# A change to a kernel

A Trainium2 kernel in Tile for eight cores. Each change is traced through the code before it is run; then its result is given, and at the end why.

## The inputs

From the reference program:

~~~python
kernel_name = 'mk_xattn_ffn_d1_seqx_r4_0c28ee'
~~~

The reference program's inputs, by name, type and shape, before any split over the cores:

~~~text
x: bfloat16 [8, 256, 256]
ctx_1024: bfloat16 [8, 256, 256]
L0_xattn_Wq: bfloat16 [256, 256]
L0_xattn_bq: bfloat16 [256]
L0_xattn_Wk: bfloat16 [256, 256]
L0_xattn_bk: bfloat16 [256]
L0_xattn_Wv: bfloat16 [256, 256]
L0_xattn_bv: bfloat16 [256]
L0_xattn_Wo: bfloat16 [256, 256]
L0_xattn_bo: bfloat16 [256]
L0_ffn_Wr: bfloat16 [8, 256]
L0_ffn_W1: bfloat16 [8, 1024, 256]
L0_ffn_b1: bfloat16 [8, 1024]
L0_ffn_W2: bfloat16 [8, 256, 1024]
L0_ffn_b2: bfloat16 [8, 256]
~~~

## The kernel

This version passes the check below.

~~~python
from concourse import mybir
from concourse.masks import make_identity
BF = mybir.dt.bfloat16
F32 = mybir.dt.float32
I32 = mybir.dt.int32
U32 = mybir.dt.uint32
A = mybir.AluOpType
AF = mybir.ActivationFunctionType
AX = mybir.AxisListType
E = mybir.EngineType
SAFE2 = 16.0 * 60.0 * 60.0
ALL = ("core_a", "core_b", "hbm")
def input_shard_spec():
    return {"x": (ALL, None, None), "ctx_1024": (ALL, None, None)}
def kernel(tc, ins, outs):
    nc = tc.nc
    out = outs[0]
    x = ins["x"][0]
    ctx = ins["ctx_1024"][0]
    Wq, Wk, Wv, Wo = (ins[f"L0_xattn_W{c}"][:, :] for c in "qkvo")
    bq, bv, bo = (ins[f"L0_xattn_b{c}"] for c in "qvo")
    Wr = ins["L0_ffn_Wr"][:, :]
    W1, b1 = ins["L0_ffn_W1"], ins["L0_ffn_b1"]
    W2, b2 = ins["L0_ffn_W2"], ins["L0_ffn_b2"]
    V, S, G, T = nc.vector, nc.scalar, nc.gpsimd, nc.tensor
    with (
        tc.sbuf_pool(name="const", bufs=1) as cp,
        tc.sbuf_pool(name="work", bufs=2) as wp,
        tc.psum_pool(name="ps", bufs=1) as pp,
        tc.manual_schedule(engines={E.PE, E.Activation, E.DVE, E.Pool}),
    ):
        BUFS = {"t": 3, "m": 1, "o": 1, "h": 2, "y": 1}
        def ps(tag, shape, dt, name):
            return pp.tile(shape, dt, name=name, tag=tag, bufs=BUFS[tag])
        ctxT = cp.tile([128, 2, 256], BF, name="ctxT")
        WvT = cp.tile([128, 2, 256], BF, name="WvT")
        WoT = cp.tile([128, 2, 256], BF, name="WoT")
        W1T = [cp.tile([128, 2, 1024], BF, name=f"W1T{e}") for e in range(8)]
        W2T = [cp.tile([128, 8, 256], BF, name=f"W2T{e}") for e in range(8)]
        xin = [cp.tile([128, 256], BF, name=f"xin{t}") for t in range(2)]
        Wqn = cp.tile([128, 2, 256], BF, name="Wqn")
        Wkn = cp.tile([128, 2, 256], BF, name="Wkn")
        Wrn = cp.tile([8, 256], BF, name="Wrn")
        b1n = cp.tile([64, 128], BF, name="b1n")
        b2n = cp.tile([8, 256], BF, name="b2n")
        bvo = cp.tile([1, 2, 256], BF, name="bvo")
        bpad = cp.tile([1, 16, 32], BF, name="bpad")
        ident = cp.tile([128, 128], BF, name="ident")
        r2 = "(t p) c -> p t c"
        S.dma_start(xin[0][:], x[0:128, :])
        S.dma_start(Wkn[:], Wk.rearrange(r2, p=128))
        S.dma_start(Wqn[:], Wq.rearrange(r2, p=128))
        S.dma_start(xin[1][:], x[128:256, :])
        nc.sync.dma_start_transpose(ctxT[:], ctx)
        nc.sync.dma_start_transpose(WvT[:], Wv)
        nc.sync.dma_start_transpose(WoT[:], Wo)
        for e in range(8):
            nc.sync.dma_start_transpose(W1T[e][:], W1[e])
            nc.sync.dma_start_transpose(W2T[e][:], W2[e])
        wz = cp.tile([128, 256], BF, name="wz")
        V.memset(wz[:], 0.0)
        make_identity(nc, ident[:])
        V.memset(bpad[:, :, 16:32], 0.0)
        G.dma_start(bpad[:, :, 0:16], bq[:].rearrange("(o h d) -> o h d", o=1, d=16))
        iota_i = cp.tile([128, 8], I32, name="iota_i")
        G.iota(iota_i[:], pattern=[[1, 8]], base=0, channel_multiplier=0)
        G.dma_start(bvo[:, 0, :], bv[:].unsqueeze(0))
        G.dma_start(bvo[:, 1, :], bo[:].unsqueeze(0))
        G.dma_start(Wrn[:], Wr)
        G.dma_start(b1n[:], b1[:, :].rearrange("e (t m) -> (e t) m", m=128))
        mhalf = cp.tile([128, 1], F32, name="mhalf")
        V.memset(mhalf[:], -0.5)
        ones = cp.tile([1, 256], BF, name="ones")
        V.memset(ones[:], 1.0)
        WkP = cp.tile([128, 2, 16, 32], BF, name="WkP")
        V.memset(WkP[:, :, :, 16:32], 0.0)
        WqP = cp.tile([128, 2, 16, 32], BF, name="WqP")
        V.memset(WqP[:, :, :, 16:32], 0.0)
        Vaug = cp.tile([128, 2, 16, 17], BF, name="Vaug")
        V.memset(Vaug[:, :, :, 16:17], 1.0)
        colones = cp.tile([128, 1], BF, name="colones")
        V.memset(colones[:], 1.0)
        blk = cp.tile([128, 4], BF, name="blk")
        V.memset(blk[:], 0.0)
        for j in range(4):
            V.memset(blk[32 * j : 32 * j + 32, j : j + 1], 1.0)
        identF = cp.tile([128, 128], F32, name="identF")
        V.tensor_copy(identF[:], ident[:])
        iota8 = cp.tile([128, 8], F32, name="iota8")
        V.tensor_copy(iota8[:], iota_i[:])
        dz = wp.tile([128, 1], F32, name="dz")
        S.copy(dz[:], mhalf[:])
        wu = ps("y", [128, 256], F32, "wu")
        for i in range(18):
            T.matmul(wu[:], wz[:, 0:128], wz[:], start=True, stop=True)
        def pad_tr(nat, nm):
            p = ps("t", [128, 2, 2, 128], BF, "p" + nm)
            for c in range(2):
                for o in range(2):
                    T.transpose(p[:, c, o, :], nat[:, o, c * 128 : c * 128 + 128], ident[:])
            return p
        def pad_copy(p, dst):
            v = [p[:, c].rearrange("p o (h d) -> p (o h) d", d=16) for c in range(2)]
            V.tensor_copy(dst[:, 0, :, 0:16], v[0])
            S.copy(dst[:, 1, :, 0:16], v[1])
        def wslice(w, c, g):
            return w[:, c, 4 * g : 4 * g + 4, :].rearrange("p a b -> p (a b)")
        def q_mm(o, t, g, last=True):
            T.matmul(o, bpad[:, 4 * g : 4 * g + 4, :].rearrange("o a b -> o (a b)"), ones[:, 0:128], start=True, stop=False)
            for c in range(2):
                T.matmul(o, wslice(WqP, c, g), xnT[t][:, c, :], start=False, stop=(last and c == 1))
        def ln_stats(src, nm):
            st = wp.tile([128, 6], F32, name="st" + nm)
            mv = wp.tile([128, 2], F32, name="mv" + nm)
            ve = wp.tile([128, 1], F32, name="ve" + nm)
            rs = wp.tile([128, 1], F32, name="rs" + nm)
            V.bn_stats(st[:], src[:])
            V.bn_aggr(mv[:], st[:])
            V.tensor_scalar(ve[:], mv[:, 1:2], 1e-5, None, op0=A.add)
            G.tensor_tensor(rs[:], ve[:], mhalf[:], op=A.pow)
            return mv, rs
        def ln_apply(dst, src, mv, rs):
            V.tensor_scalar(dst[:], src[:], mv[:, 0:1], rs[:, 0:1], op0=A.subtract, op1=A.mult)
        KT = cp.tile([128, 4, 256], BF, name="KT")
        xnT = [cp.tile([128, 2, 128], BF, name=f"xnT{t}") for t in range(2)]
        QT = [cp.tile([128, 4, 128], BF, name=f"QT{t}") for t in range(2)]
        xn = [cp.tile([128, 256], BF, name=f"xn{t}") for t in range(2)]
        def k_mm(gp):
            kp = ps("h", [128, 2, 256], F32, "kp")
            for i in range(2):
                for c in range(2):
                    T.matmul(kp[:, i, :], wslice(WkP, c, 2 * gp + i), ctxT[:, c, :], start=(c == 0), stop=(c == 1))
            return kp
        def x_tr(t):
            xp = ps("t", [128, 2, 128], BF, "xp")
            for c in range(2):
                T.transpose(xp[:, c, :], xn[t][:, c * 128 : c * 128 + 128], ident[:])
            return xp
        a0 = ln_stats(xin[0], "a0")
        pk = pad_tr(Wkn, "wk")
        pad_copy(pk, WkP)
        pq = pad_tr(Wqn, "wq")
        ln_apply(xn[0], xin[0], *a0)
        xp0 = x_tr(0)
        S.copy(xnT[0][:], xp0[:])
        pad_copy(pq, WqP)
        k0 = k_mm(0)
        V.tensor_copy(KT[:, 0:2, :], k0[:])
        k1 = k_mm(1)
        qp0 = [ps("y", [128, 2, 128], F32, "qp0"), ps("m", [128, 2, 128], F32, "qp1")]
        for gp in range(2):
            for i in range(2):
                q_mm(qp0[gp][:, i, :], 0, 2 * gp + i)
            if gp == 0:
                S.copy(QT[0][:, 0:2, :], qp0[0][:])
        V.tensor_copy(QT[0][:, 2:4, :], qp0[1][:])
        S.copy(KT[:, 2:4, :], k1[:])
        PT = [cp.tile([128, 16, 2, 128], BF, name=f"PT{t}") for t in range(2)]
        Ops = [None, None]
        def st_mm(dst, n, q):
            g0, j = 2 * (n // 4), n % 4
            r = slice(32 * j, 32 * j + 32)
            for i in range(2):
                for k in range(2):
                    T.matmul(dst[:, i, k, :], KT[r, g0 + i, k * 128 : k * 128 + 128], q[r, i, :], start=True, stop=True)
        def st(t, n):
            g0 = 2 * (n // 4)
            tp = ps("t", [128, 2, 2, 128], F32, "tp")
            st_mm(tp, n, QT[t][:, g0 : g0 + 2, :])
            return tp
        def ex(t, n, tp):
            h0 = 8 * (n // 4) + n % 4
            return S.activation(PT[t][:, h0 : h0 + 5 : 4, :, :], tp[:], AF.Exp, scale=0.25)
        def pv(t, n):
            h0 = 8 * (n // 4) + n % 4
            for h in (h0, h0 + 4):
                for k in range(2):
                    T.matmul(Ops[t][:, h, 0:17], PT[t][:, h, k, :], Vaug[:, k, h, :], start=(k == 0), stop=(k == 1))
        def true_max_attention(t):
            negI = wp.tile([128, 128], BF, name="negI")
            V.tensor_scalar(negI[:], ident[:], -1.0, None, op0=A.mult)
            onerow = wp.tile([128, 128], BF, name="onerow")
            V.memset(onerow[:], 1.0)
            stg = wp.tile([128, 4, 128], BF, name="stg")
            V.memset(stg[:], 0.0)
            for gp in range(2):
                g0 = 2 * gp
                for j in range(4):
                    sp = ps("h", [128, 2, 256], F32, "sp")
                    r = slice(32 * j, 32 * j + 32)
                    for i in range(2):
                        T.matmul(sp[:, i, :], QT[t][r, g0 + i, :], KT[r, g0 + i, :], start=True, stop=True)
                    V.tensor_reduce(stg[:, g0 : g0 + 2, 32 * j], sp[:], axis=AX.X, op=A.max)
                mT = ps("y", [128, 2, 128], F32, "mT")
                for i in range(2):
                    T.matmul(mT[:, i, :], stg[:, g0 + i, :], negI[:], start=True, stop=True)
                ms = wp.tile([128, 2, 128], BF, name="ms")
                V.tensor_copy(ms[:], mT[:])
                for j in range(4):
                    tp = ps("m", [128, 2, 2, 128], F32, "tpm")
                    r = slice(32 * j, 32 * j + 32)
                    for i in range(2):
                        for k in range(2):
                            T.matmul(tp[:, i, k, :], KT[r, g0 + i, k * 128 : k * 128 + 128], QT[t][r, g0 + i, :], start=True, stop=False)
                            T.matmul(tp[:, i, k, :], onerow[r, :], ms[r, i, :], start=False, stop=True)
                    ex(t, 4 * gp + j, tp)
                    pv(t, 4 * gp + j)
        tps = {}
        for n in range(2):
            tps[0, n] = st(0, n)
            ex(0, n, tps[0, n])
        a1 = ln_stats(xin[1], "a1")
        for k in range(2):
            vp = ps("h", [128, 256], F32, "vp")
            for c in range(2):
                T.matmul(vp[:], ctxT[:, c, k * 128 : k * 128 + 128], WvT[:, c, :], start=(c == 0), stop=(c == 1))
            V.tensor_copy(Vaug[:, k, :, 0:16], vp[:].rearrange("p (h d) -> p h d", d=16))
        tps[0, 2] = st(0, 2)
        ex(0, 2, tps[0, 2])
        ln_apply(xn[1], xin[1], *a1)
        Ops[0] = ps("o", [128, 16, 32], F32, "Ops0")
        pv(0, 0)
        tps[0, 3] = st(0, 3)
        ex(0, 3, tps[0, 3])
        xp1 = ps("m", [128, 2, 128], BF, "xp1")
        for c in range(2):
            T.transpose(xp1[:, c, :], xn[1][:, c * 128 : c * 128 + 128], ident[:])
        V.tensor_copy(xnT[1][:], xp1[:])
        KS = wp.tile([128, 4, 256], BF, name="KS")
        V.tensor_tensor(KS[:], KT[:], KT[:], op=A.mult)
        pv(0, 1)
        tps[0, 4] = st(0, 4)
        ex(0, 4, tps[0, 4])
        qp1 = ps("y", [128, 4, 128], F32, "qpB")
        for g in range(4):
            q_mm(qp1[:, g, :], 1, g)
        V.tensor_copy(QT[1][:], qp1[:])
        QS = [wp.tile([128, 4, 128], BF, name=f"QS{t}") for t in range(2)]
        for t in range(2):
            V.tensor_tensor(QS[t][:], QT[t][:], QT[t][:], op=A.mult)
        pv(0, 2)
        tps[0, 5] = st(0, 5)
        ex(0, 5, tps[0, 5])
        nrm = ps("m", [128, 4, 4, 4], F32, "nrm")
        for g in range(4):
            for k in range(2):
                T.matmul(nrm[:, k, g, :], KS[:, g, k * 128 : k * 128 + 128], blk[:], start=True, stop=True)
        for t in range(2):
            for g in range(4):
                T.matmul(nrm[:, 2 + t, g, :], QS[t][:, g, :], blk[:], start=True, stop=True)
        nm = wp.tile([128, 2], F32, name="nm")
        V.tensor_reduce(nm[:], nrm[:].rearrange("p (a b) g j -> p a (b g j)", a=2), axis=AX.X, op=A.max)
        pv(0, 3)
        tps[0, 6] = st(0, 6)
        ex(0, 6, tps[0, 6])
        nt = ps("m", [1, 2, 128], F32, "nt")
        for i in range(2):
            T.matmul(nt[:, i, :], nm[:, i : i + 1], identF[:], start=True, stop=True)
        n2 = wp.tile([1, 2], F32, name="n2")
        V.tensor_reduce(n2[:], nt[:], axis=AX.X, op=A.max)
        bnd = wp.tile([1, 1], F32, name="bnd")
        V.tensor_tensor(bnd[:], n2[:, 0:1], n2[:, 1:2], op=A.mult)
        flag = wp.tile([1, 1], I32, name="flag")
        V.tensor_scalar(flag[:], bnd[:], SAFE2, None, op0=A.is_gt)
        pv(0, 4)
        tps[0, 7] = st(0, 7)
        ex(0, 7, tps[0, 7])
        boX = cp.tile([1, 256], BF, name="boX")
        WrT = cp.tile([128, 2, 8], F32, name="WrT")
        b1T = cp.tile([128, 64], F32, name="b1T")
        cps = ps("h", [128, 2], F32, "cps")
        for c in range(2):
            T.matmul(cps[:, c : c + 1], bvo[:, 0, c * 128 : c * 128 + 128], ones[:, 0:1], start=True, stop=True)
        colb = wp.tile([128, 2], BF, name="colb")
        V.tensor_copy(colb[:], cps[:])
        wrp = ps("h", [128, 2, 8], BF, "wrp")
        for c in range(2):
            T.transpose(wrp[:, c, :], Wrn[:, c * 128 : c * 128 + 128], ident[0:8, 0:8])
        V.tensor_copy(WrT[:], wrp[:])
        b1p = ps("m", [128, 64], BF, "b1p")
        T.transpose(b1p[:], b1n[:], ident[0:64, 0:64])
        V.tensor_copy(b1T[:], b1p[:])
        G.dma_start(b2n[:], b2[:, :])
        pv(0, 5)
        tps[1, 0] = st(1, 0)
        bop = ps("h", [1, 256], F32, "bop")
        T.matmul(bop[:], colb[:, 0:1], WoT[:, 0, :], start=True, stop=False)
        T.matmul(bop[:], colb[:, 1:2], WoT[:, 1, :], start=False, stop=False)
        T.matmul(bop[:], ones[:, 0:1], bvo[:, 1, :], start=False, stop=True)
        V.tensor_copy(boX[:], bop[:])
        pv(0, 6)
        tps[1, 1] = st(1, 1)
        pv(0, 7)
        tps[1, 2] = st(1, 2)
        unsafe = nc.values_load(flag[0:1, 0:1], min_val=0, max_val=1, engines=[E.PE, E.DVE, E.Activation])
        with tc.If(unsafe != 0):
            true_max_attention(0)
        x1 = [cp.tile([128, 256], F32, name=f"x1{t}") for t in range(2)]
        x2 = [cp.tile([128, 256], F32, name=f"x2{t}") for t in range(2)]
        x2T = [cp.tile([128, 2, 128], BF, name=f"x2T{t}") for t in range(2)]
        x2F = [cp.tile([128, 2, 128], F32, name=f"x2F{t}") for t in range(2)]
        wgt = [cp.tile([128, 8], F32, name=f"wgt{t}") for t in range(2)]
        acc = [cp.tile([128, 256], F32, name=f"acc{t}") for t in range(2)]
        OT = [cp.tile([128, 2, 128], BF, name=f"OT{t}") for t in range(2)]
        On = [cp.tile([128, 256], BF, name=f"On{t}") for t in range(2)]
        def tail_norm(t):
            rec = wp.tile([128, 16], F32, name="rec")
            V.reciprocal(rec[:], Ops[t][:, :, 16])
            V.tensor_tensor(
                On[t][:].rearrange("p (h d) -> p h d", d=16),
                Ops[t][:, :, 0:16],
                rec[:].unsqueeze(2).to_broadcast([128, 16, 16]),
                op=A.mult,
            )
        def tail_tr(t):
            op_ = ps("m", [128, 2, 128], BF, "op_")
            for c in range(2):
                T.transpose(op_[:, c, :], On[t][:, c * 128 : c * 128 + 128], ident[:])
            V.tensor_copy(OT[t][:], op_[:])
        def tail_wo(t):
            xo = ps("m", [128, 256], F32, "xo")
            T.matmul(xo[:], ones[:, 0:128], boX[:], start=True, stop=False)
            for c in range(2):
                T.matmul(xo[:], OT[t][:, c, :], WoT[:, c, :], start=False, stop=(c == 1))
            V.tensor_tensor(x1[t][:], xo[:], xin[t][:], op=A.add)
            return ln_stats(x1[t], f"b{t}")
        def tail_x2(t):
            xp = ps("m", [128, 2, 128], F32, "xp2")
            for c in range(2):
                T.transpose(xp[:, c, :], x2[t][:, c * 128 : c * 128 + 128], identF[:])
            V.tensor_copy(x2T[t][:], xp[:])
            V.tensor_copy(x2F[t][:], xp[:])
        def route_a(t):
            lg = ps("m", [128, 8], F32, "lg")
            for c in range(2):
                T.matmul(lg[:], x2F[t][:, c, :], WrT[:, c, :], start=(c == 0), stop=(c == 1))
            sc = wp.tile([128, 8], F32, name="sc")
            m8 = wp.tile([128, 8], F32, name="m8")
            i8 = wp.tile([128, 8], U32, name="i8")
            V.tensor_copy(sc[:], lg[:])
            V.max(m8[:], sc[:])
            V.max_index(i8[:], m8[:], sc[:])
            d = wp.tile([128, 1], F32, name="d")
            V.tensor_tensor(d[:], m8[:, 1:2], m8[:, 0:1], op=A.subtract)
            fi = wp.tile([128, 2], F32, name="fi")
            V.tensor_copy(fi[:], i8[:, 0:2])
            return d, fi
        def route_b(t, d, fi):
            th = wp.tile([128, 1], F32, name="th")
            S.activation(th[:], d[:], AF.Tanh, scale=0.5)
            w12 = wp.tile([128, 2], F32, name="w12")
            V.tensor_scalar(w12[:, 0:1], th[:], -0.5, 0.5, op0=A.mult, op1=A.add)
            V.tensor_scalar(w12[:, 1:2], th[:], 0.5, 0.5, op0=A.mult, op1=A.add)
            oh = wp.tile([128, 2, 8], F32, name="oh")
            for k in range(2):
                V.tensor_scalar(oh[:, k, :], iota8[:], fi[:, k : k + 1], w12[:, k : k + 1], op0=A.is_equal, op1=A.mult)
            V.tensor_tensor(wgt[t][:], oh[:, 0, :], oh[:, 1, :], op=A.add)
            wgb = wp.tile([128, 8], BF, name=f"wgb{t}")
            V.tensor_copy(wgb[:], wgt[t][:])
            return wgb
        def route_c(t, wgb):
            wTp = ps("m", [8, 128], BF, "wTp")
            T.transpose(wTp[:], wgb[:], ident[:])
            wT = wp.tile([8, 128], BF, name="wT")
            V.tensor_copy(wT[:], wTp[:])
            return wT
        def route_d(t, wT):
            b2p = ps("m", [128, 256], F32, "b2p")
            T.matmul(b2p[:], wT[:], b2n[:], start=True, stop=True)
            V.tensor_tensor(acc[t][:], b2p[:], x1[t][:], op=A.add)
        def s1(n):
            tps[1, n] = st(1, n)
        def e1(n):
            ex(1, n, tps[1, n])
        tail_norm(0)
        e1(0)
        s1(3)
        e1(1)
        Ops[1] = ps("o", [128, 16, 32], F32, "Ops1")
        tail_tr(0)
        pv(1, 0)
        s1(4)
        e1(2)
        bq0 = tail_wo(0)
        pv(1, 1)
        s1(5)
        e1(3)
        pv(1, 2)
        s1(6)
        e1(4)
        pv(1, 3)
        s1(7)
        e1(5)
        e1(6)
        e1(7)
        for n in range(4, 8):
            pv(1, n)
        ln_apply(x2[0], x1[0], *bq0)
        with tc.If(unsafe != 0):
            true_max_attention(1)
        fin = [cp.tile([128, 256], BF, name=f"fin{t}") for t in range(2)]
        warm = wp.tile([128, 1], F32, name="warm")
        S.activation(warm[:], mhalf[:], AF.Gelu)
        def w1_half(t, e, hT, half):
            ph = ps("h", [128, 4, 128], F32, "ph")
            for i in range(4):
                m = 4 * half + i
                for c in range(2):
                    T.matmul(ph[:, i, :], W1T[e][:, c, m * 128 : m * 128 + 128], x2T[t][:, c, :], start=(c == 0), stop=(c == 1))
            if half == 0:
                for i in range(4):
                    S.activation(hT[:, i, :], ph[:, i, :], AF.Gelu, bias=b1T[:, e * 8 + i : e * 8 + i + 1])
            else:
                hb = wp.tile([128, 4, 128], F32, name="hb")
                V.tensor_tensor(hb[:], ph[:], b1T[:, e * 8 + 4 : e * 8 + 8].unsqueeze(2).to_broadcast([128, 4, 128]), op=A.add)
                S.activation(hT[:, 4:8, :], hb[:], AF.Gelu)
        def w2_mm(t, e, hT):
            py = ps("y", [128, 256], F32, "py")
            for m in range(8):
                T.matmul(py[:], hT[:, m, :], W2T[e][:, m, :], start=(m == 0), stop=(m == 7))
            return py
        def w2_acc(t, e, py, last):
            dst = fin if last else acc
            V.scalar_tensor_tensor(dst[t][:], py[:], wgt[t][:, e : e + 1], acc[t][:], op0=A.mult, op1=A.add)
        box = {}
        tail_x2(0)
        def f0():
            box["r0"] = route_a(0)
        def f1():
            box["wgb0"] = route_b(0, *box["r0"])
        def f2():
            tail_tr(1)
        def f3():
            box["wT0"] = route_c(0, box["wgb0"])
        def f4():
            box["b1"] = tail_wo(1)
        def f5():
            route_d(0, box["wT0"])
        def f6():
            ln_apply(x2[1], x1[1], *box["b1"])
        def f7():
            tail_x2(1)
        def f8():
            box["r1"] = route_a(1)
        def f9():
            box["wgb1"] = route_b(1, *box["r1"])
        def f10():
            box["wT1"] = route_c(1, box["wgb1"])
        def f11():
            route_d(1, box["wT1"])
        side = {
            (0, 0): [f0, lambda: tail_norm(1)],
            (0, 1): [f1, f2],
            (0, 2): [],
            (1, 0): [f3, f4],
            (1, 1): [f5],
            (1, 2): [],
            (2, 0): [f6],
            (2, 1): [f7],
            (3, 0): [f8],
            (3, 1): [f9],
            (4, 0): [f10],
            (4, 1): [f11],
        }
        order = [(0, 0), (0, 1), (0, 2), (0, 3), (1, 0), (1, 1), (1, 2), (1, 3), (0, 4), (0, 5), (1, 4), (0, 6), (0, 7), (1, 5), (1, 6), (1, 7)]
        prev = None
        for u, (t, e) in enumerate(order):
            hT = wp.tile([128, 8, 128], BF, name="hT")
            for half in range(2):
                w1_half(t, e, hT, half)
                for f in side.get((u, half), ()):
                    f()
            if prev is not None:
                py = w2_mm(*prev)
                w2_acc(prev[0], prev[1], py, prev[1] == 7)
            prev = (t, e, hT)
        py = w2_mm(*prev)
        w2_acc(1, 7, py, True)
        every = [cp.tile([128, 8, 256], BF, name=f"every{t}") for t in range(2)]
        ov = out[:, :, :].rearrange("r (t p) h -> t p r h", p=128)
        for t in range(2):
            G.tensor_copy(every[t][:, 0, 0:8], fin[0][:, 0:8])
        with tc.collective(replica_groups=[list(range(8))], shared_outs=[every[0][:], every[1][:]], sems=2) as cc:
            for t in range(2):
                cc.remote_dma_broadcast_einops(every[t][:], fin[t][:], remote_sem=cc.sems[t], repeat="R p f -> S p R f")
                cc.wait_inc(cc.sems[t], 16, acquire=[every[t][:]])
                nc.sync.dma_start(ov[t], every[t][:])
~~~

## The check

Each version is built for the chip and then run in the instruction-level simulator with its race detector on. The run must end, and the outputs must be finite and agree with the reference within bounds. A version can fail by a data race, a semaphore race, a deadlock, NaN or inf, wrong values, a read of memory that it has not written, or a refusal by the build. The simulator fills memory that was never written with NaN and refuses most reads of bytes that still belong to an earlier tile. Tile gives a tile its slot at its first write; tiles of one tag take their slots in the order in which the code first writes them, while other ready work may be reordered; a deadlock over slots is found when the kernel is built.

## Change 1, to the kernel above

~~~diff
--- before.py
+++ after.py
@@ -50,7 +50,6 @@
         S.dma_start(xin[0][:], x[0:128, :])
         S.dma_start(Wkn[:], Wk.rearrange(r2, p=128))
         S.dma_start(Wqn[:], Wq.rearrange(r2, p=128))
-        S.dma_start(xin[1][:], x[128:256, :])
         nc.sync.dma_start_transpose(ctxT[:], ctx)
         nc.sync.dma_start_transpose(WvT[:], Wv)
         nc.sync.dma_start_transpose(WoT[:], Wo)
@@ -64,6 +63,7 @@
         G.dma_start(bpad[:, :, 0:16], bq[:].rearrange("(o h d) -> o h d", o=1, d=16))
         iota_i = cp.tile([128, 8], I32, name="iota_i")
         G.iota(iota_i[:], pattern=[[1, 8]], base=0, channel_multiplier=0)
+        G.dma_start(xin[1][:], x[128:256, :])
         G.dma_start(bvo[:, 0, :], bv[:].unsqueeze(0))
         G.dma_start(bvo[:, 1, :], bo[:].unsqueeze(0))
         G.dma_start(Wrn[:], Wr)
@@ -90,19 +90,20 @@
         V.tensor_copy(iota8[:], iota_i[:])
         dz = wp.tile([128, 1], F32, name="dz")
         S.copy(dz[:], mhalf[:])
-        wu = ps("y", [128, 256], F32, "wu")
-        for i in range(18):
-            T.matmul(wu[:], wz[:, 0:128], wz[:], start=True, stop=True)
+        wu = ps("h", [128, 256], F32, "wu")
+        def warm_pe(n):
+            for _ in range(n):
+                T.matmul(wu[:], wz[:, 0:128], wz[:], start=True, stop=True)
+        warm_pe(14)
         def pad_tr(nat, nm):
             p = ps("t", [128, 2, 2, 128], BF, "p" + nm)
             for c in range(2):
                 for o in range(2):
                     T.transpose(p[:, c, o, :], nat[:, o, c * 128 : c * 128 + 128], ident[:])
             return p
-        def pad_copy(p, dst):
-            v = [p[:, c].rearrange("p o (h d) -> p (o h) d", d=16) for c in range(2)]
-            V.tensor_copy(dst[:, 0, :, 0:16], v[0])
-            S.copy(dst[:, 1, :, 0:16], v[1])
+        def pad_copy(p, dst, c, eng):
+            v = p[:, c].rearrange("p o (h d) -> p (o h) d", d=16)
+            (eng.copy if eng is S else eng.tensor_copy)(dst[:, c, :, 0:16], v)
         def wslice(w, c, g):
             return w[:, c, 4 * g : 4 * g + 4, :].rearrange("p a b -> p (a b)")
         def q_mm(o, t, g, last=True):
@@ -125,8 +126,10 @@
         xnT = [cp.tile([128, 2, 128], BF, name=f"xnT{t}") for t in range(2)]
         QT = [cp.tile([128, 4, 128], BF, name=f"QT{t}") for t in range(2)]
         xn = [cp.tile([128, 256], BF, name=f"xn{t}") for t in range(2)]
+        KS = cp.tile([128, 4, 256], BF, name="KS")
+        QS = [cp.tile([128, 4, 128], BF, name=f"QS{t}") for t in range(2)]
         def k_mm(gp):
-            kp = ps("h", [128, 2, 256], F32, "kp")
+            kp = ps("ht"[gp], [128, 2, 256], F32, "kp")
             for i in range(2):
                 for c in range(2):
                     T.matmul(kp[:, i, :], wslice(WkP, c, 2 * gp + i), ctxT[:, c, :], start=(c == 0), stop=(c == 1))
@@ -138,23 +141,27 @@
             return xp
         a0 = ln_stats(xin[0], "a0")
         pk = pad_tr(Wkn, "wk")
-        pad_copy(pk, WkP)
+        pad_copy(pk, WkP, 0, V)
+        pad_copy(pk, WkP, 1, S)
+        ln_apply(xn[0], xin[0], *a0)
+        a1 = ln_stats(xin[1], "a1")
+        k0 = k_mm(0)
+        S.copy(KT[:, 0:2, :], k0[:])
         pq = pad_tr(Wqn, "wq")
-        ln_apply(xn[0], xin[0], *a0)
         xp0 = x_tr(0)
-        S.copy(xnT[0][:], xp0[:])
-        pad_copy(pq, WqP)
-        k0 = k_mm(0)
-        V.tensor_copy(KT[:, 0:2, :], k0[:])
+        pad_copy(pq, WqP, 0, V)
+        V.tensor_copy(xnT[0][:], xp0[:])
+        pad_copy(pq, WqP, 1, V)
         k1 = k_mm(1)
-        qp0 = [ps("y", [128, 2, 128], F32, "qp0"), ps("m", [128, 2, 128], F32, "qp1")]
-        for gp in range(2):
-            for i in range(2):
-                q_mm(qp0[gp][:, i, :], 0, 2 * gp + i)
-            if gp == 0:
-                S.copy(QT[0][:, 0:2, :], qp0[0][:])
-        V.tensor_copy(QT[0][:, 2:4, :], qp0[1][:])
         S.copy(KT[:, 2:4, :], k1[:])
+        G.tensor_tensor(KS[:], KT[:], KT[:], op=A.mult)
+        def q_all(t):
+            for gp, tag in enumerate("ym"):
+                qp = ps(tag, [128, 2, 128], F32, f"qp{gp}")
+                for i in range(2):
+                    q_mm(qp[:, i, :], t, 2 * gp + i)
+                V.tensor_copy(QT[t][:, 2 * gp : 2 * gp + 2, :], qp[:])
+        q_all(0)
         PT = [cp.tile([128, 16, 2, 128], BF, name=f"PT{t}") for t in range(2)]
         Ops = [None, None]
         def st_mm(dst, n, q):
@@ -186,7 +193,7 @@
             for gp in range(2):
                 g0 = 2 * gp
                 for j in range(4):
-                    sp = ps("h", [128, 2, 256], F32, "sp")
+                    sp = ps("m", [128, 2, 256], F32, "sp")
                     r = slice(32 * j, 32 * j + 32)
                     for i in range(2):
                         T.matmul(sp[:, i, :], QT[t][r, g0 + i, :], KT[r, g0 + i, :], start=True, stop=True)
@@ -197,7 +204,7 @@
                 ms = wp.tile([128, 2, 128], BF, name="ms")
                 V.tensor_copy(ms[:], mT[:])
                 for j in range(4):
-                    tp = ps("m", [128, 2, 2, 128], F32, "tpm")
+                    tp = ps("y", [128, 2, 2, 128], F32, "tpm")
                     r = slice(32 * j, 32 * j + 32)
                     for i in range(2):
                         for k in range(2):
@@ -206,41 +213,31 @@
                     ex(t, 4 * gp + j, tp)
                     pv(t, 4 * gp + j)
         tps = {}
-        for n in range(2):
-            tps[0, n] = st(0, n)
-            ex(0, n, tps[0, n])
-        a1 = ln_stats(xin[1], "a1")
+        def se(t, n):
+            tps[t, n] = st(t, n)
+            ex(t, n, tps[t, n])
+        se(0, 0)
         for k in range(2):
-            vp = ps("h", [128, 256], F32, "vp")
+            vp = ps("hy"[k], [128, 256], F32, "vp")
             for c in range(2):
                 T.matmul(vp[:], ctxT[:, c, k * 128 : k * 128 + 128], WvT[:, c, :], start=(c == 0), stop=(c == 1))
             V.tensor_copy(Vaug[:, k, :, 0:16], vp[:].rearrange("p (h d) -> p h d", d=16))
-        tps[0, 2] = st(0, 2)
-        ex(0, 2, tps[0, 2])
+        se(0, 1)
         ln_apply(xn[1], xin[1], *a1)
+        se(0, 2)
         Ops[0] = ps("o", [128, 16, 32], F32, "Ops0")
-        pv(0, 0)
-        tps[0, 3] = st(0, 3)
-        ex(0, 3, tps[0, 3])
+        V.tensor_tensor(QS[0][:], QT[0][:], QT[0][:], op=A.mult)
         xp1 = ps("m", [128, 2, 128], BF, "xp1")
         for c in range(2):
             T.transpose(xp1[:, c, :], xn[1][:, c * 128 : c * 128 + 128], ident[:])
         V.tensor_copy(xnT[1][:], xp1[:])
-        KS = wp.tile([128, 4, 256], BF, name="KS")
-        V.tensor_tensor(KS[:], KT[:], KT[:], op=A.mult)
+        se(0, 3)
+        pv(0, 0)
+        q_all(1)
+        V.tensor_tensor(QS[1][:], QT[1][:], QT[1][:], op=A.mult)
+        se(0, 4)
         pv(0, 1)
-        tps[0, 4] = st(0, 4)
-        ex(0, 4, tps[0, 4])
-        qp1 = ps("y", [128, 4, 128], F32, "qpB")
-        for g in range(4):
-            q_mm(qp1[:, g, :], 1, g)
-        V.tensor_copy(QT[1][:], qp1[:])
-        QS = [wp.tile([128, 4, 128], BF, name=f"QS{t}") for t in range(2)]
-        for t in range(2):
-            V.tensor_tensor(QS[t][:], QT[t][:], QT[t][:], op=A.mult)
-        pv(0, 2)
-        tps[0, 5] = st(0, 5)
-        ex(0, 5, tps[0, 5])
+        warm_pe(2)
         nrm = ps("m", [128, 4, 4, 4], F32, "nrm")
         for g in range(4):
             for k in range(2):
@@ -248,23 +245,23 @@
         for t in range(2):
             for g in range(4):
                 T.matmul(nrm[:, 2 + t, g, :], QS[t][:, g, :], blk[:], start=True, stop=True)
-        nm = wp.tile([128, 2], F32, name="nm")
+        nm = wp.tile([128, 2], BF, name="nm")
         V.tensor_reduce(nm[:], nrm[:].rearrange("p (a b) g j -> p a (b g j)", a=2), axis=AX.X, op=A.max)
-        pv(0, 3)
-        tps[0, 6] = st(0, 6)
-        ex(0, 6, tps[0, 6])
+        se(0, 5)
+        pv(0, 2)
+        warm_pe(2)
         nt = ps("m", [1, 2, 128], F32, "nt")
         for i in range(2):
-            T.matmul(nt[:, i, :], nm[:, i : i + 1], identF[:], start=True, stop=True)
+            T.matmul(nt[:, i, :], nm[:, i : i + 1], ident[:], start=True, stop=True)
         n2 = wp.tile([1, 2], F32, name="n2")
         V.tensor_reduce(n2[:], nt[:], axis=AX.X, op=A.max)
         bnd = wp.tile([1, 1], F32, name="bnd")
         V.tensor_tensor(bnd[:], n2[:, 0:1], n2[:, 1:2], op=A.mult)
         flag = wp.tile([1, 1], I32, name="flag")
         V.tensor_scalar(flag[:], bnd[:], SAFE2, None, op0=A.is_gt)
-        pv(0, 4)
-        tps[0, 7] = st(0, 7)
-        ex(0, 7, tps[0, 7])
+        se(0, 6)
+        pv(0, 3)
+        warm_pe(2)
         boX = cp.tile([1, 256], BF, name="boX")
         WrT = cp.tile([128, 2, 8], F32, name="WrT")
         b1T = cp.tile([128, 64], F32, name="b1T")
@@ -277,21 +274,23 @@
         for c in range(2):
             T.transpose(wrp[:, c, :], Wrn[:, c * 128 : c * 128 + 128], ident[0:8, 0:8])
         V.tensor_copy(WrT[:], wrp[:])
+        se(0, 7)
+        pv(0, 4)
         b1p = ps("m", [128, 64], BF, "b1p")
         T.transpose(b1p[:], b1n[:], ident[0:64, 0:64])
         V.tensor_copy(b1T[:], b1p[:])
         G.dma_start(b2n[:], b2[:, :])
+        warm_pe(2)
+        tps[1, 0] = st(1, 0)
         pv(0, 5)
-        tps[1, 0] = st(1, 0)
         bop = ps("h", [1, 256], F32, "bop")
         T.matmul(bop[:], colb[:, 0:1], WoT[:, 0, :], start=True, stop=False)
         T.matmul(bop[:], colb[:, 1:2], WoT[:, 1, :], start=False, stop=False)
         T.matmul(bop[:], ones[:, 0:1], bvo[:, 1, :], start=False, stop=True)
         V.tensor_copy(boX[:], bop[:])
+        tps[1, 1] = st(1, 1)
         pv(0, 6)
-        tps[1, 1] = st(1, 1)
         pv(0, 7)
-        tps[1, 2] = st(1, 2)
         unsafe = nc.values_load(flag[0:1, 0:1], min_val=0, max_val=1, engines=[E.PE, E.DVE, E.Activation])
         with tc.If(unsafe != 0):
             true_max_attention(0)
@@ -372,37 +371,43 @@
             tps[1, n] = st(1, n)
         def e1(n):
             ex(1, n, tps[1, n])
+        e1(0)
+        e1(1)
         tail_norm(0)
-        e1(0)
+        s1(2)
+        e1(2)
         s1(3)
-        e1(1)
+        e1(3)
+        warm_pe(4)
+        tail_tr(0)
         Ops[1] = ps("o", [128, 16, 32], F32, "Ops1")
-        tail_tr(0)
         pv(1, 0)
         s1(4)
-        e1(2)
+        e1(4)
+        warm_pe(2)
         bq0 = tail_wo(0)
         pv(1, 1)
         s1(5)
-        e1(3)
+        e1(5)
         pv(1, 2)
+        warm_pe(2)
         s1(6)
-        e1(4)
+        e1(6)
         pv(1, 3)
+        warm_pe(3)
         s1(7)
-        e1(5)
-        e1(6)
         e1(7)
+        ln_apply(x2[0], x1[0], *bq0)
         for n in range(4, 8):
             pv(1, n)
-        ln_apply(x2[0], x1[0], *bq0)
+            warm_pe(2)
         with tc.If(unsafe != 0):
             true_max_attention(1)
         fin = [cp.tile([128, 256], BF, name=f"fin{t}") for t in range(2)]
         warm = wp.tile([128, 1], F32, name="warm")
         S.activation(warm[:], mhalf[:], AF.Gelu)
         def w1_half(t, e, hT, half):
-            ph = ps("h", [128, 4, 128], F32, "ph")
+            ph = ps("ht"[half], [128, 4, 128], F32, "ph")
             for i in range(4):
                 m = 4 * half + i
                 for c in range(2):
@@ -423,7 +428,9 @@
             dst = fin if last else acc
             V.scalar_tensor_tensor(dst[t][:], py[:], wgt[t][:, e : e + 1], acc[t][:], op0=A.mult, op1=A.add)
         box = {}
+        warm_pe(2)
         tail_x2(0)
+        warm_pe(3)
         def f0():
             box["r0"] = route_a(0)
         def f1():
@@ -463,19 +470,21 @@
             (4, 1): [f11],
         }
         order = [(0, 0), (0, 1), (0, 2), (0, 3), (1, 0), (1, 1), (1, 2), (1, 3), (0, 4), (0, 5), (1, 4), (0, 6), (0, 7), (1, 5), (1, 6), (1, 7)]
-        prev = None
+        hTs = []
+        def run_w2(u):
+            t, e = order[u]
+            w2_acc(t, e, w2_mm(t, e, hTs[u]), e == 7)
         for u, (t, e) in enumerate(order):
-            hT = wp.tile([128, 8, 128], BF, name="hT")
+            hTs.append(wp.tile([128, 8, 128], BF, name="hT", bufs=4))
             for half in range(2):
-                w1_half(t, e, hT, half)
+                w1_half(t, e, hTs[u], half)
                 for f in side.get((u, half), ()):
                     f()
-            if prev is not None:
-                py = w2_mm(*prev)
-                w2_acc(prev[0], prev[1], py, prev[1] == 7)
-            prev = (t, e, hT)
-        py = w2_mm(*prev)
-        w2_acc(1, 7, py, True)
+            if 1 <= u < 14:
+                run_w2(u - 1)
+        run_w2(13)
+        run_w2(14)
+        run_w2(15)
         every = [cp.tile([128, 8, 256], BF, name=f"every{t}") for t in range(2)]
         ov = out[:, :, :].rearrange("r (t p) h -> t p r h", p=128)
         for t in range(2):
~~~

### Trace

1. Hunks in order.
 - `xin[1]` load moves from the Activation queue to the Pool queue.
 - `wu` moves from tag y to tag h; `warm_pe(n)` rewrites it from many later places.
 - `pad_copy` gains `c, eng`.
 - KS and QS move from `wp` to `cp`. `k_mm(1)` uses tag t.
 - The prologue is reordered; KS is squared on Pool; `q_all(t)` uses tags y then m.
 - `true_max_attention`: `sp` goes to m, `tpm` to y.
 - `se` fuses st and ex; `vp` uses h then y; the pv calls shift later.
 - `nm` becomes BF and `nt` uses `ident`.
 - `tps[1, 2]` moves behind the If; the t=1 tail is reordered.
 - `ph` uses h for half 0 and t for half 1.
 - `hT` has bufs=4, and the last W2 steps are delayed.

2. `G.dma_start(xin[1][:], x[128:256, :])`: is a cast involved, or can `ln_stats(xin[1], "a1")` read early? `xin[0]` takes the same x into the same BF type on the Activation queue, and the Trainium skill's DMA page ties casts to the Pool queue, so x is already BF. The read is a tracked dependency on the tile, and the DMA is issued before `a1` in the text. No hole here.

3. PSUM count: t 3, m 1, o 1, h 2, y 1 = 8 banks, unchanged. Every new shape fits one 2 KiB bank: `kp` is 2·256·4 = 2048 bytes, `ph` 4·128·4 = 2048, `tpm` 2·2·128·4 = 2048, `sp` 2048.

4. `wu` is the chief suspicion. It is first written by `warm_pe(14)` and last written by the `warm_pe(3)` after `tail_x2(0)`. It therefore holds one h slot, A, across the whole attention. Can later h tiles starve? They are k0, vp for k=0, cps, wrp and bop. k0 takes B and is freed by `S.copy(KT[:, 0:2, :], k0[:])`. vp then takes B and is freed by its Vaug copy. cps is freed by the `colb` copy, wrp by the `WrT` copy, bop by the `boX` copy. Each reader stands ahead of the next h write in the text, so at most one is live besides `wu`. Slots come from a free pool, so B is handed out again and A is not demanded. A strict rotation would make vp ask for A while `wu` has later writers, which would be a cycle; allocation from free slots does not demand that.

5. After the last `warm_pe`, `ph` at u=0 half 0 takes a free h slot. At u=1 the other becomes free, its last accessor being an earlier PE matmul. There is no cycle at the handover.

6. Tag t, 3 slots, PE order: pk, pq, xp0, k1, then tp(0,0)... k1 needs pk freed; pk's readers are `pad_copy(pk, WkP, 0, V)` and `(…, 1, S)`, ahead of k1 and not dependent on it. tp(0,0) and tp(0,1) take the slots of pq and xp0, freed by two DVE copies and the xnT copy, all ahead; tp(0,2) needs k1 freed by `S.copy(KT[:, 2:4, :], k1[:])`. From there `se` reads each tile at once. tp(1,0) and tp(1,1) stay live across the first If; the If body no longer names t or h. Behind it `s1(2)` takes the third slot, and `s1(3)` needs `e1(0)`, which Activation meets first. `s1(4)`..`s1(7)` follow the same pattern. ph at half 1 needs slots released by e1(5)..e1(7). This closes with all readers earlier.

7. Tags m and y. `q_all(0)`: qp0 in y, copied, qp1 in m, copied. vp for k=1 takes y after the qp0 copy. xp1 takes m after the qp1 copy and is itself copied to xnT[1]. `q_all(1)` takes y after the Vaug copy and m after the xp1 copy. nrm, nt, b1p follow in m, each reduced or copied before the next. In the If, sp (m) is reduced each trip; mT (y) is copied to ms before the first tpm (y), and each tpm is read by `ex` before the next. For gp=1, mT waits for the last tpm's exp. No tile is waited on by its own successor.

8. New operands. `G.tensor_tensor(KS[:], KT[:], KT[:], op=A.mult)` reads and writes SBUF only, so the Pool engine's ban on PSUM is not touched. Both halves of KT are written by Activation copies before it. The nrm matmuls read KS afterwards through a tracked wait. `eng is S` compares the very object passed, so copy and tensor_copy are chosen rightly. All four pad_copy calls appear: c=0 and c=1 for each of WkP and WqP.

9. Could `nm` in BF be refused as low-precision accumulation, or upset the flag? The op is max, and `V.tensor_reduce(stg[...], sp[:], ..., op=A.max)` already writes a BF tile from F32 PSUM in the passing build. `ident` is BF, so the matmul operand types agree. A BF rounding shifts each norm by under 0.4 percent; the threshold 57600 sits on a deliberately safe bound, and either branch computes the same softmax. Harmless.

10. Accumulation groups: does `warm_pe` between groups clear bits? `first_mm` clears only its own bank's region, by the Trainium skill's PSUM page, and `wu` is alone in its bank. In Ops, each head's k=0 and k=1 matmuls stay adjacent inside `pv`. In `w2_mm` and `q_mm` no call intervenes either.

11. Reads before writes. pv(0,0) follows se(0,0) and both Vaug copies. pv(0,4) follows se(0,7); pv(0,5..7) follow too. QS[0], QS[1] and KS precede nrm. For t=1, e1 runs 0..7, s1 runs 2..7 plus the two before the If, pv runs 0..7. Ops[1] is first written at `pv(1, 0)`, after `tail_norm(0)` has read Ops[0]. The moved `ln_apply(x2[0], …)` needs x1[0] and bq0, both from the earlier `tail_wo(0)`.

12. W2 schedule. u=1 runs 0, a middle u=7 runs 6, u=13 runs 12; u=14 and 15 run none; then 13, 14, 15. All sixteen run once, in order. Live hT at u=15: 13, 14, 15, so three of four slots. acc[0] is set by f5 at (1,1), before `run_w2(0)` at the end of u=1; acc[1] by f11 at (4,1), before `run_w2(4)` at u=5. Entry 12 is (0,7), giving fin[0]; entry 15 is (1,7), giving fin[1]. Two additional hT slots cost 4 KiB per partition; the large weights are about 64 KiB, so space is not near the limit.

13. Weighing: no fault was followed to a failure. The riskiest new access is the long-lived `wu` in tag h; it is closed by each other h tile being read out, such as `S.copy(KT[:, 0:2, :], k0[:])`, before the next needs the remaining free slot. The forecast is that the build finds no cycle and the outputs agree.

Verdict before the run: it passes the check (chance of passing: 84 in 100).

### Result

The version passed the check.

## Why change 1 passed

A near version deadlocked:

~~~text
concourse.bass_interp.DeadlockException: Deadlock detected!
Tile sp_484 (needed by I-477, BassTileConditionalBlock from kernel.py::295) is waiting for a slot of tag 'h' of pool 'ps' (bufs=2); only 1 of that tag's slots is held (by wu_195), but this control-flow block can't start until as many are free as its body uses.
If the tiles on a line above must be live at the same time, raise bufs= for their tag or give some of them another tag.
Core 0, ins I-654, InstActivation from kernel.py::180 deadlocked waiting for instruction I-477, BassTileConditionalBlock from kernel.py::295 to start in instruction I-654
[cut]
~~~

From that version to this one:

~~~diff
--- before.py
+++ after.py
@@ -194,5 +194,5 @@
                 g0 = 2 * gp
                 for j in range(4):
-                    sp = ps("h", [128, 2, 256], F32, "sp")
+                    sp = ps("m", [128, 2, 256], F32, "sp")
                     r = slice(32 * j, 32 * j + 32)
                     for i in range(2):
@@ -205,5 +205,5 @@
                 V.tensor_copy(ms[:], mT[:])
                 for j in range(4):
-                    tp = ps("t", [128, 2, 2, 128], F32, "tpm")
+                    tp = ps("y", [128, 2, 2, 128], F32, "tpm")
                     r = slice(32 * j, 32 * j + 32)
                     for i in range(2):
~~~

The riskiest place is the pair of `with tc.If(unsafe != 0):` blocks. `wu` now has a slot of tag h (bufs 2), and `warm_pe` keeps writing it after both blocks, lastly in the `warm_pe(3)` behind `tail_x2(0)`. It cannot be released before either block.

The deciding rule comes from the message: a control-flow block "can't start until as many are free as its body uses". In the near version the body wrote `sp` in h, and `wu_195` held one of the two slots until instructions behind the block. The block and `wu` therefore waited on each other, although in the code's order each `sp` is reduced before the next is written.

Here `sp = ps("m", ...)` takes h out of the body, which now allocates PSUM only in m and y, one slot each. Before the first If, the last m tile, `b1p`, is copied to `b1T` and the last y tile to `QT[1]`; before the second, `xo` is read into `x1`.

Moving `tpm` from t to y likely matters too: `tps[1, 0]` and `tps[1, 1]` hold two of three t slots across the first If. The message printed names only h.

The earlier kernel also had `sp` in h, but its `wu` lay in y and was written only before the If.

On a chip. No chip run of this version is shown, and a pass in the simulator leaves that open.

The trace in hindsight. The forecast was right, but its central reason was incomplete. Step 6 touched the deciding fact in passing, "the If body no longer names t or h", without the rule that makes it matter. Its "no longer" is false for t: the earlier body used h, y and m. Step 13 says the long-lived `wu` "is closed by each other h tile being read out"; that does not suffice, since in the near version each `sp` was also reduced before the next and it still deadlocked. It also takes that neither If body uses h. The last sentence of step 7 is the wrong way round: a successor does wait for its predecessor, as `mT` does for the last `tpm`, and what counts is that no tile waits for its own successor. The counts recomputed in steps 3, 6, 9 and 12 hold. The pass settles the slot doubts of steps 4 to 7 for this build.

To carry over. When a change keeps a PSUM tile live across a `tc.If`, check its tag against every tag the If body allocates: the whole block waits until as many slots are free as its body uses, even if the body reads each tile out before the next.
